# A change to a kernel

A Trainium2 kernel in raw Bass. Each change is traced through the code before it is run; then its result is given, and at the end why.

## The inputs

The reference program's inputs, by name, type and shape:

~~~text
x: float32 [16, 112, 256]
ctx_1024: float32 [16, 375, 256]
mask_Bx1xS2_ik1: int32 [16, 1, 375]
L0_xattn_Wq: float32 [256, 256]
L0_xattn_bq: float32 [256]
L0_xattn_Wk: float32 [256, 256]
L0_xattn_bk: float32 [256]
L0_xattn_Wv: float32 [256, 256]
L0_xattn_bv: float32 [256]
L0_xattn_Wo: float32 [256, 256]
L0_xattn_bo: float32 [256]
L0_xattn_g0: float32 [256]
L0_xattn_beta0: float32 [256]
L0_ffn_gate_w: float32 [256, 8]
L0_ffn_gate_b: float32 [8]
L0_ffn_rw1: float32 [8, 256, 512]
L0_ffn_rb1: float32 [8, 512]
L0_ffn_rw2: float32 [8, 256, 512]
L0_ffn_rb2: float32 [8, 512]
L0_ffn_rw3: float32 [8, 512, 256]
L0_ffn_rb3: float32 [8, 256]
L0_ffn_sw1: float32 [2, 256, 512]
L0_ffn_sb1: float32 [2, 512]
L0_ffn_sw2: float32 [2, 256, 512]
L0_ffn_sb2: float32 [2, 512]
L0_ffn_sw3: float32 [2, 512, 256]
L0_ffn_sb3: float32 [2, 256]
L1_xattn_Wq: float32 [256, 256]
L1_xattn_Wk: float32 [256, 256]
L1_xattn_Wv: float32 [256, 256]
L1_xattn_Wo: float32 [256, 256]
L1_ffn_W: float32 [256, 256]
L1_ffn_b: float32 [256]
L1_ffn_V_r: float32 [256, 32]
L1_ffn_C: float32 [256, 32]
~~~

## The kernel

This version passes the check below. Parts that the changes do not touch are left out, as marked.

~~~python
from contextlib import ExitStack
import concourse.bass as bass
from concourse import mybir
F32 = mybir.dt.float32
BF16 = mybir.dt.bfloat16
I32 = mybir.dt.int32
ALU = mybir.AluOpType
AX_X = mybir.AxisListType.X
ACT = mybir.ActivationFunctionType
P = 128
B, S, D = 16, 112, 256
K = 375
# ... lines 13 to 15 left out
C = D // P
G = 4
NG = B // G
GS = G * S
E, SE, H = 8, 2, 512
# ... lines 21 to 25 left out
DONE = tuple((2 * (i + 1) * GS + E * (P - 1)) // P for i in range(NG))
# ... lines 27 to 43 left out
def first_layer(nc, ctx, stages, then, dram, x_res, xh_moe, weight1, weight2, slots, expert_row, row_base, weights, mhalf, ps, bank, ident, ones, tiles_ready, scattered, new_semaphore, pool_semaphore, block):
    def sb(name, shape, dt=F32):
        return ctx.enter_context(nc.sbuf_tensor(name, shape, dt))
# ... lines 47 to 49 left out
    (ctxT, ctxn, mask_i, drop, keep, sc, scm, probs, pT, uT, qT, xhT, xh), (wk1, wv1, cT, ka, kr, va), (sw1, sw2, sw3, gluT) = stages
    add = drop
    GE = G * E
    given = gluT[:].rearrange("p m t -> p (m t)")
    wq_t, wk_t, wv_t, wo = (given[:, k * C * D:(k + 1) * C * D].rearrange("p (c n) -> p c n", c=C) for k in range(4))
    wqk = sb("wqk", [P, C, D])
# ... lines 56 to 62 stand in the diff
    bo_b = sb("bo_b", [S, D])
# ... lines 64 to 70 stand in the diff
    mv = sb("mv", [S, G, 2])
    rstd = sb("rstd", [S, G])
    cq = sb("cq", [S, G])
    nmx = sb("nmx", [S, G])
    mx = sb("mx", [S, G])
    rsum = sb("rsum", [S, G])
# ... lines 77 to 83 stand in the diff
    lower = sb("lower", [S, E, E])
    steps = sb("steps", [S, NT_E])
    tiles = sb("tiles", [S, NTILE])
    region = sb("region", [P, E])
    partition = sb("partition", [P, 1])
    zeros = sb("zeros", [P, D])
    logits = sb("logits", [S, G, E])
# ... lines 91 to 97 left out
    both = sb("both", [S, G, E])
# ... lines 99 to 120 left out
    moves = sb("moves", [S, 2, B])
    pad_f = sb("pad_f", [P, E])
    pads = sb("pads", [P, E], I32)
    s = {n: sem(n) for n in (
# ... lines 125 to 133 stand in the diff
    NORMS = {("x", 0): 0, ("x", 1): 1, ("a", 0): 2, ("h", 0): 3, ("x", 2): 4, ("a", 1): 5, ("h", 1): 6, ("x", 3): 7,
             ("a", 2): 8, ("h", 2): 9, ("a", 3): 10, ("h", 3): 11}
    TURNS = {("x", 0): 0, ("x", 1): 1, ("h", 0): 2, ("x", 2): 3, ("h", 1): 4, ("x", 3): 5, ("h", 2): 6, ("h", 3): 7}
    U = SE * HM
# ... lines 138 to 146 left out
    def _(sp):
# ... lines 148 to 175 left out
        sp.dma_start(wk1[:], dram["wk1_t"].rearrange("(c p) n -> p c n", p=P)).then_inc(s["wk1_in"], 16)
        sp.dma_start(wv1[:], dram["wv1_t"].rearrange("(c p) n -> p c n", p=P)).then_inc(s["wv1_in"], 16)
        load_context(0, 3)
        load_inputs(1)
# ... lines 180 to 186 stand in the diff
            sp.wait_ge(s["u_ps"], j + 1)
            sp.wait_ge(s["v_ps"], j + 1)
            load_context(1, j)
# ... lines 190 to 194 left out
        for dst, name in ((before, "before"), (iota, "iota"), (lower, "lower"), (steps, "steps"), (tiles, "tiles"), (region, "region"), (partition, "partition")):
            sp.dma_start(dst[:], dram[name]).then_inc(s["route_in"], 16)
        sp.wait_ge(s["zeros_ready"], 1)
        sp.dma_start(dram["xg"][E * REGION:ROWS, :].rearrange("(t p) d -> p t d", p=P),
                     zeros[:].unsqueeze(1).to_broadcast([P, E, D])).then_inc(s["idle_rows"], 16)
# ... lines 200 to 227 left out
    def _(pool):
        n = Count()
        def load_mask(b):
            pool.dma_start(mask_i[:, b % 2, :], dram["mask"][b].to_broadcast([S, K])).then_inc(s[f"mask_in{b % 2}"], 16)
        def mask(b):
# ... lines 233 to 240 left out
            pool.tensor_scalar(keep[:, j, :], drop[:, j, :], -1.0, 1.0, ALU.mult, ALU.add).then_inc(s["kept"], 1)
            pool.wait_ge(s["kept"], b + 1)
            pool.tensor_scalar(add[:, j, :], drop[:, j, :], NEG, None, ALU.mult).then_inc(s["keep_ready"], 1)
        def power(what, i):
            pool.wait_ge(s["mv_ready"], NORMS[what, i] + 1)
            pool.tensor_scalar(rstd[:], mv[:, :, 1], EPS, None, ALU.add).then_inc(s["pool"], 1)
            pool.wait_ge(s["pool"], n())
            pool.tensor_tensor(rstd[:], rstd[:], mhalf[:], ALU.pow).then_inc(s["rstd_ready"], 1)
        def add_bias(i):
            pool.wait_ge(s["sb3_ready"], 2)
            pool.wait_ge(s["xh1_ready"], (i + 1) * G)
            pool.tensor_tensor(x_res[:, i * G:(i + 1) * G, :], x_res[:, i * G:(i + 1) * G, :],
                               sb3_b[:, 0, :].unsqueeze(1).to_broadcast([S, G, D]), ALU.add).then_inc(s["sb3_added"], 1)
        pool.memset(ones[:], 1.0).then_inc(s["ones_ready"], 1)
# ... lines 255 to 264 left out
        pool.wait_ge(s["small_in"], 16 * 6)
        pool.tensor_tensor(sb3_b[:, 0, :], sb3_b[:, 0, :], sb3_b[:, 1, :], ALU.add).then_inc(s["sb3_ready"], 1)
        pool.wait_ge(s["sb3_ready"], 1)
        pool.tensor_scalar(sb3_b[:, 0, :], sb3_b[:, 0, :], 1.0 / SE, None, ALU.mult).then_inc(s["sb3_ready"], 1)
# ... lines 269 to 292 left out
        for j in range(G):
            pool.wait_ge(s["p12_ps"], (NG - 1) * U + j + 1)
# ... lines 295 to 297 left out
        for e in range(E):
            if e % 2 == 0:
                pool.wait_ge(s["p12_ps"], (NG - 1) * U + G + e // 2 + 1)
# ... lines 301 to 305 left out
    def _(v):
        V, done = nc.vector, s["dve"]
        n = Count()
        def mean_var(what, i, src):
# ... lines 310 to 312 left out
            for j in range(G):
# ... lines 314 to 316 left out
                else:
                    V.bn_aggr(mv[:, j, :], stat[:, j, :]).then_inc(s["mv_ready"], 1)
        def normalized(what, i, dst, sign):
            v.wait_ge(s["mv_ready"], NORMS[what, i] + 1)
            v.wait_ge(s["rstd_ready"], NORMS[what, i] + 1)
            for j in range(G):
                V.tensor_scalar(dst(j), x_res[:, i * G + j, :], mv[:, j, 0:1], rstd[:, j:j + 1],
                                ALU.subtract, ALU.mult).then_inc(sign, 1)
        def input_stats(i):
            v.wait_ge(s[f"x_in{i}"], 16)
            mean_var("x", i, lambda j: x_res[:, i * G + j, :])
        def input_normalized(i):
            if i:
# ... lines 330 to 342 stand in the diff
                                   ALU.add, ALU.mult).then_inc(s["s_read"], 1)
            v.wait_ge(s["s_read"], b + 1)
            V.tensor_tensor_reduce(out=scm[:, b % 2, :], in0=sc[:, b % 2, :], in1=add[:, j, :], scale=1.0,
                                   scalar=-3e38, op0=ALU.add, op1=ALU.max, accum_out=mx[:, j:j + 1]).then_inc(done, 1)
            v.wait_ge(done, n())
            V.tensor_scalar(nmx[:, j:j + 1], mx[:, j:j + 1], -1.0, None, ALU.mult).then_inc(s["max_ready"], 1)
# ... lines 349 to 353 left out
        def o_out(b):
# ... lines 355 to 359 left out
            V.scalar_tensor_tensor(o_sb[:, j, :], bank[7][0:S, D:2 * D], rrec[:, j:j + 1], bo_b[:],
                                   ALU.mult, ALU.add).then_inc(s["o_read"], 1)
        def output_stats(i):
            v.wait_ge(s["o_read"], i * G + G)
            mean_var("a", i, lambda j: o_sb[:, j, :])
        def centred(i):
            v.wait_ge(s["small_in"], 16 * 6)
            v.wait_ge(s["mv_ready"], NORMS["a", i] + 1)
            for j in range(G):
                V.scalar_tensor_tensor(o_sb[:, j, :], o_sb[:, j, :], mv[:, j, 0:1], g0_b[:], ALU.subtract, ALU.mult).then_inc(done, 1)
                n()
        def scaled(i, at):
            v.wait_ge(s["rstd_ready"], NORMS["a", i] + 1)
            for j in range(G):
                v.wait_ge(done, at - (G - 1 - j))
                V.scalar_tensor_tensor(o_sb[:, j, :], o_sb[:, j, :], rstd[:, j:j + 1], beta_b[:], ALU.mult, ALU.add).then_inc(done, 1)
                n()
        def added(i, at):
            for j in range(G):
                v.wait_ge(done, at - (G - 1 - j))
                V.tensor_tensor(x_res[:, i * G + j, :], x_res[:, i * G + j, :], o_sb[:, j, :], ALU.add).then_inc(done, 1)
# ... lines 381 to 384 left out
        def hidden_normalized(i):
            normalized("h", i, lambda j: xh_moe[:, i * G + j, :], s["xh1_ready"])
        def glu(i, m):
            v.wait_ge(s["silu_ready"], i * U + (m + 1))
            if i and m == 0:
                v.wait_ge(s["sh_ps"], i * G)
            V.scalar_tensor_tensor(gluT[:, m, :], bank[up_in(i, m)[1]][:, 0:GS], sb12[:, 1, m:m + 1], silu[:, m % 2, :],
                                   ALU.add, ALU.mult).then_inc(s["glu_ready"], 1)
        def shared_out(i, j):
            b = i * G + j
            v.wait_ge(s["sb3_added"], i + 1)
            v.wait_ge(s["sh_ps"], b + 1)
            V.scalar_tensor_tensor(x_res[:, b, :], bank[j % 2][0:S, 0:D], 1.0 / SE, x_res[:, b, :], ALU.mult, ALU.add).then_inc(s["sh_read"], 1)
# ... lines 398 to 406 left out
        def wide(ap):
            return ap.unsqueeze(2).to_broadcast([S, G, E])
        def over_tokens(ap):
# ... lines 410 to 416 stand in the diff
            V.tensor_tensor(gates[:], logits[:], wide(top[:]), ALU.subtract).then_inc(s["sub_ready"], 1)
        def gates_weighted(i):
            v.wait_ge(s["exp_ready"], i + 1)
# ... lines 420 to 423 left out
            V.tensor_tensor(gates[:], gates[:], wide(top[:]), ALU.mult).then_inc(done, 1)
            n()
        def chosen(i, weight, one):
# ... lines 427 to 432 left out
            V.tensor_scalar(hit[:], hit[:], -float(E), float(E), ALU.mult, ALU.add).then_inc(done, 1)
            v.wait_ge(done, n())
            V.tensor_tensor(cand[:], hit[:], over_tokens(iota[:]), ALU.add).then_inc(done, 1)
# ... lines 436 to 438 left out
            V.tensor_tensor(one, over_tokens(iota[:]), wide(index[:]), ALU.is_equal).then_inc(done, 1)
            n()
        def first_out(i):
            v.wait_ge(done, n.now())
            V.scalar_tensor_tensor(gates[:].rearrange("p b e -> p (b e)"), one1[:, i * G:(i + 1) * G, :].rearrange("p b e -> p (b e)"), -2.0,
                                   gates[:].rearrange("p b e -> p (b e)"), ALU.mult, ALU.add).then_inc(done, 1)
# ... lines 445 to 448 left out
        def slotted(i):
# ... lines 450 to 454 left out
            for j in range(G):
                v.wait_ge(done, n())
                V.tensor_tensor(run[:, j + 1, :], run[:, j, :], bank[6][:, GE + j * E:GE + (j + 1) * E], ALU.add).then_inc(done, 1)
            V.tensor_tensor(slot[:], bank[6][0:S, 0:GE].rearrange("p (b e) -> p b e", e=E), run[0:S, 0:G, :], ALU.add).then_inc(s["pos_read"], 1)
# ... lines 459 to 461 left out
            for k, one in enumerate((one1, one2)):
                V.tensor_tensor(cand[:], one[:, group, :], slot[:], ALU.mult).then_inc(done, 1)
# ... lines 464 to 473 left out
        def tiles_counted():
            V.memset(upto[:, 0, :], 0.0).then_inc(done, 1)
            v.wait_ge(done, n())
            V.tensor_tensor(over[:], counts[:].rearrange("p g e -> p (g e)").unsqueeze(2).to_broadcast([S, SEG, NT_E]),
                            steps[:].unsqueeze(1).to_broadcast([S, SEG, NT_E]), ALU.is_gt).then_inc(done, 1)
# ... lines 479 to 485 left out
            V.tensor_tensor(prod[:], lower[:].unsqueeze(1).to_broadcast([S, NG, E, E]),
                            ntile[:].unsqueeze(2).to_broadcast([S, NG, E, E]), ALU.mult).then_inc(done, 1)
# ... lines 488 to 490 left out
            V.tensor_tensor(first[:, 0:SEG].rearrange("p (g e) -> p g e", e=E), before_e[:],
                            before_g[:, 0:NG].unsqueeze(2).to_broadcast([S, NG, E]), ALU.add).then_inc(done, 1)
# ... lines 493 to 495 left out
        def segments_begun():
            v.wait_ge(done, n.now())
            V.tensor_tensor(started[:], tiles[:].unsqueeze(2).to_broadcast([S, NTILE, SEG]),
                            first[:, 1:].unsqueeze(1).to_broadcast([S, NTILE, SEG]), ALU.is_ge).then_inc(done, 1)
# ... lines 500 to 502 left out
        def experts_of_tiles():
            V.tensor_reduce(wraps[:], started[:, :, E - 1::E], axis=AX_X, op=ALU.add).then_inc(done, 1)
            n()
            V.scalar_tensor_tensor(row_of[:], upto[:, 0:NG, :], float(P), region[0:S, :].unsqueeze(1).to_broadcast([S, NG, E]),
                                   ALU.mult, ALU.add).then_inc(done, 1)
            v.wait_ge(done, n())
            V.scalar_tensor_tensor(expert_f[:], wraps[:], -float(E), begun[:], ALU.mult, ALU.add).then_inc(done, 1)
            V.scalar_tensor_tensor(at_first[:, 0:SEG], first[:, 0:SEG], -float(P), row_of[:].rearrange("p g e -> p (g e)"),
                                   ALU.mult, ALU.add).then_inc(done, 1)
            V.tensor_scalar(at_first[:, SEG:], first[:, SEG:], -float(P), float(E * REGION), ALU.mult, ALU.add).then_inc(done, 1)
# ... lines 513 to 517 left out
        def rows_of_tiles():
            v.wait_ge(done, n.now())
            V.tensor_tensor(started[:], started[:], jump[:].unsqueeze(1).to_broadcast([S, NTILE, SEG]), ALU.mult).then_inc(done, 1)
# ... lines 521 to 523 left out
        def moves_of_tiles():
            v.wait_ge(done, n.now())
            V.scalar_tensor_tensor(base_f[:], tiles[:], float(P), base_f[:], ALU.mult, ALU.add).then_inc(done, 1)
            v.wait_ge(done, n())
            V.tensor_copy(row_base[:], base_f[0:1, :]).then_inc(tiles_ready, 1)
            V.scalar_tensor_tensor(shift[:], tiles[:], float(P), base_f[:], ALU.mult, ALU.subtract).then_inc(done, 1)
            n()
        def tiles_behind(k):
            v.wait_ge(done, n.now())
            V.tensor_tensor(behind, slot_f[:, k, :].unsqueeze(2).to_broadcast([S, B, NTILE]),
                            base_f[:].unsqueeze(1).to_broadcast([S, B, NTILE]), ALU.subtract).then_inc(done, 1)
            v.wait_ge(done, n())
            V.scalar_tensor_tensor(within, behind, float(P), shift[:].unsqueeze(1).to_broadcast([S, B, NTILE]),
                                   ALU.is_lt, ALU.mult).then_inc(done, 1)
            n()
        def slots_of_outputs(k):
            v.wait_ge(done, n.now())
            V.scalar_tensor_tensor(within, behind, 0.0, within, ALU.is_ge, ALU.mult).then_inc(done, 1)
# ... lines 542 to 546 left out
            V.tensor_copy(slots[:, k, :], moves[:, k, :]).then_inc(done, 1)
            n()
        input_stats(0)
        v.wait_ge(s["bias_in"], 32)
# ... lines 551 to 557 stand in the diff
        input_normalized(0)
        v.wait_ge(s["fold_ps"], 2)
        V.tensor_copy(wvo[:, 0, :], bank[2][:, 0:D])
# ... lines 561 to 568 stand in the diff
        scores(1)
        v.wait_ge(s["fold_ps"], 4)
        V.tensor_copy(bo_b[:], bank[2][0:S, D:2 * D]).then_inc(s["folded"], 1)
        scores(2)
        v.wait_ge(s["folded"], 4)
        u_out(0)
        scores(3)
# ... lines 576 to 588 left out
        output_stats(0)
        centred(0)
        at = n.now()
        scaled(0, at)
# ... lines 593 to 601 stand in the diff
            scores(i * G + 2)
            u_out(i * G)
            scores(i * G + 3)
            o_out(i * G)
# ... lines 606 to 644 left out
            hidden_normalized(i)
            if i + 1 < NG:
                keys(b + 1)
                shared_out(i - 1, 1)
# ... lines 649 to 654 stand in the diff
        gates_weighted(i)
        chosen(i, weight1, one1)
        first_out(i)
        chosen(i, weight2, one2)
# ... lines 659 to 689 left out
    def _(a):
        A = nc.scalar.activation
        a.dma_start(wq_t, dram["wq_t"].rearrange("(c p) n -> p c n", p=P)).then_inc(s["qk_in"], 16)
        a.dma_start(cols[:], dram["qkv_bias"]).then_inc(s["bias_in"], 16)
        a.dma_start(bo_row[:], dram["bo"].rearrange("(o n) -> o n", o=1)).then_inc(s["bias_in"], 16)
        a.dma_start(ident[:], dram["identity"]).then_inc(s["ident_in"], 16)
        def turned_over(what, i, dst):
            for c in range(C):
                a.wait_ge(s["T_ps"], TURNS[what, i] * C + (c + 1))
                A(dst[:, c, :], bank[6 + c][:, 0:GS], ACT.Copy).then_inc(s["T_ready"], 1)
        def queries(i):
# ... lines 701 to 709 stand in the diff
            A(probs[:, b % 2, :], scm[:, b % 2, :], ACT.Exp, bias=nmx[:, j:j + 1], accum_out=rsum[:, j:j + 1]).then_inc(s["p_ready"], 1)
        def p_out(b):
            a.wait_ge(s["pT_ps"], b + 1)
            if b >= 2:
                a.wait_ge(s["u_ps"], b - 1)
            A(pT[:, b % 2, :], bank[6][0:KC, 0:NKC * S], ACT.Copy).then_inc(s["pT_ready"], 1)
        def silus(i, m):
            a.wait_ge(s["p12_ps"], i * U + (m + 1))
            if i or m >= 2:
                a.wait_ge(s["glu_ready"], i * U + (m - 1))
            A(silu[:, m % 2, :], bank[up_in(i, m)[0]][:, 0:GS], ACT.Silu, bias=sb12[:, 0, m:m + 1]).then_inc(s["silu_ready"], 1)
        def keys(b):
# ... lines 722 to 724 left out
            A(ka[:, b % 2, 0, :, :], ps[:, 2:4, 0:KP], ACT.Copy).then_inc(s["k1_ready"], 1)
        def values(b):
# ... lines 727 to 730 left out
            A(va[0:KC, b % 2, 0:2, :, 0:HD], bank[lo][0:KC, :].rearrange("p (c h d) -> p c h d", c=2, d=HD), ACT.Copy)
            A(va[0:KC, b % 2, 2, :, 0:HD], bank[hi][0:KC, 0:D].rearrange("p (h d) -> p h d", d=HD), ACT.Copy).then_inc(s["v_ready"], 1)
        turned_over("x", 0, xhT)
        a.wait_ge(s["folded"], 3)
# ... lines 735 to 752 left out
        a.wait_ge(s["small_in"], 16 * 6)
        def gates_up(i):
            a.wait_ge(s["sub_ready"], i + 1)
            A(gates[:], gates[:], ACT.Exp).then_inc(s["exp_ready"], 1)
        for i in range(1, NG):
            if i == 1:
                turned_over("x", i, xhT)
# ... lines 760 to 766 stand in the diff
            exps(i * G + 2)
            p_out(i * G + 1)
            exps(i * G + 3)
# ... lines 770 to 787 left out
            if i + 1 < NG:
                for b in range(i * G + 1, (i + 1) * G):
                    keys(b)
                    if b == i * G + 2:
                        turned_over("x", i + 1, xhT)
                    elif b == i * G + 3:
                        queries(i + 1)
# ... lines 795 to 801 stand in the diff
        silus(NG - 1, 0)
        keys(15)
        for m in range(1, U):
# ... lines 805 to 808 left out
    def _(t):
        mm = nc.tensor.matmul
        def turn_over(what, i, src):
            for c in range(C):
                for j in range(G):
                    last = nc.tensor.transpose(bank[6 + c][:, j * S:(j + 1) * S], src(j)[:, c * P:(c + 1) * P], ident[0:S, 0:S])
                last.then_inc(s["T_ps"], 1)
        def inputs_over(i):
            if i:
                t.wait_ge(s["o_read"], i * G)
            t.wait_ge(s["xh_ready"], (i + 1) * G)
            turn_over("x", i, lambda j: xh[:, j, :])
        def inputs_in(i):
            t.wait_ge(s["T_ready"], TURNS["x", i] * C + C)
            if i:
                t.wait_ge(s["s_read"], i * G)
            else:
                t.wait_ge(s["folded"], 1)
            for m in range(C):
                if i == 0 and m == 1:
                    t.wait_ge(s["folded"], 3)
# ... lines 830 to 861 stand in the diff
            t.wait_ge(s["pT_ready"], b)
            for k in range(NKC):
                last = nc.tensor.transpose(bank[6][0:KC, k * S:(k + 1) * S], probs[:, b % 2, k * KC:(k + 1) * KC], ident[0:S, 0:S])
            last.then_inc(s["pT_ps"], 1)
        def u(b):
# ... lines 867 to 869 left out
            for m in range(C):
                for k in range(NKC):
                    last = mm(bank[7][:, m * S:(m + 1) * S], ctxn[:, j, k, m * P:(m + 1) * P], pT[:, b % 2, k * S:(k + 1) * S],
                              start=k == 0, stop=k == NKC - 1)
            last.then_inc(s["u_ps"], 1)
        def o(b):
            t.wait_ge(s["uT_ready"], b + 1)
            for c in range(C):
                last = mm(bank[7][0:S, D:2 * D], uT[:, b % 2, c * S:(c + 1) * S], wvo[:, c, :], start=c == 0, stop=c == C - 1)
            last.then_inc(s["o_ps"], 1)
        def up(i, m):
            if m == 0:
                t.wait_ge(s["shared_in"], 48)
                t.wait_ge(s["sh_read"], i * G)
# ... lines 884 to 888 left out
            elif m > 1:
                t.wait_ge(s["glu_ready"], i * U + (m if i < NG - 1 and m == U - 1 else m - 1))
            e, h = divmod(m, HM)
            for k, w in enumerate((sw1, sw2)):
                for c in range(C):
                    last = mm(bank[up_in(i, m)[k]][:, 0:GS], w[:, e, c, h * P:(h + 1) * P], x1T[:, c, :], start=c == 0, stop=c == C - 1)
            last.then_inc(s["p12_ps"], 1)
        def down(i, j):
            b = i * G + j
            if j < 2:
                t.wait_ge(s["glu_ready"], i * U + U)
            else:
                t.wait_ge(s["sh_read"], b - 1)
            for m in range(U):
                e, h = divmod(m, HM)
                last = mm(bank[j % 2][0:S, 0:D], gluT[:, m, j * S:(j + 1) * S], sw3[:, e, h, :], start=m == 0, stop=m == U - 1)
            last.then_inc(s["sh_ps"], 1)
        def context_T(b):
            return ctxT[:, b, :, :] if b < G else cT[:, (b - G) % 3, :, :]
        def keys(b):
# ... lines 909 to 915 left out
            for m in range(C):
                for c in range(C):
                    last = mm(ps[:, 2 + m, 0:KP], wk1[:, c, m * P:(m + 1) * P], context_T(b)[:, c, :], start=c == 0, stop=c == C - 1)
            last.then_inc(s["k_ps"], 1)
        def values(b):
# ... lines 921 to 924 left out
            for k in range(NKC):
                for c in range(C):
                    last = mm(bank[values_in(b)[k // 2]][0:KC, (k % 2) * D:(k % 2 + 1) * D], context_T(b)[:, c, k * KC:(k + 1) * KC],
                              wv1[:, c, :], start=c == 0, stop=c == C - 1)
            last.then_inc(s["v_ps"], 1)
        def positions(i):
            t.wait_ge(s["both_ready"], i + 1)
            row = both[:].rearrange("p b e -> p (b e)")
            mm(bank[6][0:S, 0:GE], before[:], row, start=True, stop=True)
            mm(bank[6][:, GE:2 * GE], ones[0:S, :], row, start=True, stop=True).then_inc(s["pos_ps"], 1)
        t.wait_ge(s["qk_in"], 16 * 2)
        for c in range(C):
            for k in range(C):
                last = mm(bank[c][:, 0:D], wq_t[:, k, c * P:(c + 1) * P], wk_t[:, k, :], start=k == 0, stop=k == C - 1)
        last.then_inc(s["fold_ps"], 1)
        t.wait_ge(s["vo_in"], 16 * 2)
        for c in range(C):
            for k in range(C):
                last = mm(bank[2 + c][:, 0:D], wv_t[:, k, c * P:(c + 1) * P], wo[:, k, :], start=k == 0, stop=k == C - 1)
        last.then_inc(s["fold_ps"], 1)
        t.wait_ge(s["ident_in"], 16)
        inputs_over(0)
        t.wait_ge(s["bias_in"], 32)
# ... lines 948 to 965 stand in the diff
        p_T(0)
        scores(2)
        u(0)
        p_T(1)
        scores(3)
        t.wait_ge(s["folded"], 4)
# ... lines 972 to 989 left out
        values(3)
        for i in range(1, NG):
            b = i * G
# ... lines 993 to 1007 stand in the diff
            p_T(b + 1)
            scores(b + 3)
            o(b)
# ... lines 1011 to 1027 left out
            t.wait_ge(s["glu_ready"], (i - 1) * U + 6)
# ... lines 1029 to 1049 left out
                if b + 3 < NV:
                    values(b + 3)
        i = NG - 1
        t.wait_ge(s["o_read"], B)
# ... lines 1054 to 1060 stand in the diff
        keys(14)
        down(i - 1, 3)
        up(i, 0)
        keys(15)
# ... lines 1065 to 1068 left out
        t.wait_ge(s["sh_read"], B)
# ... lines 1070 to 1075 left out
def routed_experts(nc, tensors, dram, expert_row, row_base, weights, weights_in, ps, bank, ident, always, tiles_ready, scattered, new_semaphore, pool_semaphore):
# ... lines 1077 to 1080 left out
    s = {n: sem("c_" + n) for n in (
        "rows_in0", "rows_in1", "rT_ps", "rT_ready", "p1_ps", "p2_ps", "h1_ready", "silu_ready", "h2_ready",
        "glu_ready", "y_ps", "y_ready", "bias_in0", "bias_in1", "w1_ready", "w2_ready")}
# ... lines 1084 to 1099 left out
    def gpsimd(pool, beside):
        pool.wait_ge(tiles_ready, 2)
        pool.wait_ge(scattered, 16 * (2 * B + E))
        def load_bias(n):
            e = pool.value_load(expert_row[0:1, n:n + 1], min_val=0, max_val=E - 1)
            pool.dma_start(rb3[:, n % 2, :], dram["rb3"][bass.ds(e, 1), :].to_broadcast([P, D])).then_inc(s[f"rb3_in{n % 2}"], 16)
# ... lines 1106 to 1115 left out
    def vector(v, beside):
        V = nc.vector
        def by_block(at):
            return at.rearrange("p (m t) -> p m t", m=HM)
        def bias(q, k):
            return rb12[:, q, k * HM:(k + 1) * HM].unsqueeze(2).to_broadcast([P, HM, P])
        def front(n):
# ... lines 1123 to 1125 left out
            V.tensor_tensor(by_block(h1[:, q, :]), by_block(bank[1 + 2 * q]), bias(q, 0), ALU.add).then_inc(s["h1_ready"], 1)
# ... lines 1127 to 1129 left out
            V.tensor_tensor(by_block(h2[:, q, :]), by_block(bank[2 + 2 * q]), bias(q, 1), ALU.add).then_inc(s["h2_ready"], 1)
            v.wait_ge(s["silu_ready"], n + 1)
            v.wait_ge(s["h2_ready"], n + 1)
            V.tensor_tensor(h2[:, q, :], h1[:, q, :], h2[:, q, :], ALU.mult).then_inc(s["glu_ready"], 1)
# ... lines 1134 to 1146 left out
    def scalar(a, beside):
        A = nc.scalar.activation
        def rowsT_out(n):
            a.wait_ge(s["rT_ps"], n + 1)
            A(rowsT[:, n % 2, :], bank[0][:, 0:C * P], ACT.Copy).then_inc(s["rT_ready"], 1)
        def silu(n):
            a.wait_ge(s["h1_ready"], n + 1)
            A(h1[:, n % 2, :], h1[:, n % 2, :], ACT.Silu).then_inc(s["silu_ready"], 1)
        def expert_of(n):
            return a.value_load(expert_row[0:1, n:n + 1], min_val=0, max_val=E - 1)
        def weights_out(n, e, k):
            if n:
                a.wait_ge(s[("p1_ps", "p2_ps")[k]], n)
            A(w12[:, k, :, :], (rw1, rw2)[k][:, e, :, :], ACT.Copy).then_inc(s[("w1_ready", "w2_ready")[k]], 1)
# ... lines 1161 to 1180 left out
    def tensor(t, beside):
        mm = nc.tensor.matmul
        def rows_T(n):
# ... lines 1184 to 1187 left out
            for c in range(C):
                last = nc.tensor.transpose(bank[0][:, c * P:(c + 1) * P], rows[:, q, c * P:(c + 1) * P], ident[:])
# ... lines 1190 to 1192 left out
        def up(n):
            q = n % 2
            t.wait_ge(s["rT_ready"], n + 1)
            for k, (ready, sign) in enumerate((("w1_ready", "p1_ps"), ("w2_ready", "p2_ps"))):
                t.wait_ge(s[ready], n + 1)
                for m in range(HM):
                    block = slice(m * P, (m + 1) * P)
                    for c in range(C):
                        last = mm(bank[1 + 2 * q + k][:, block], w12[:, k, c, block], rowsT[:, q, c * P:(c + 1) * P], start=c == 0, stop=c == C - 1)
                last.then_inc(s[sign], 1)
        def down(n, e):
            q = n % 2
            t.wait_ge(s["glu_ready"], n + 1)
            if n:
                t.wait_ge(s["y_ready"], n)
            for m in range(HM):
                last = mm(bank[6][:, 0:D], h2[:, q, m * P:(m + 1) * P], rw3[:, e, m, :], start=m == 0, stop=m == HM - 1)
# ... lines 1210 to 1226 left out
def second_layer(nc, tensors, first, routed, dram, out, x_res, weight1, weight2, slots, mhalf, ps, bank, ident, new_semaphore, pool_semaphore):
# ... lines 1228 to 1230 left out
    ((cT_1, cT_2, kst_1, vt, qst_1, kst_2, kst_3, va, pT, outT, heads, xhL, mxh, mr, mparts, mT, rec),
     (wq1, wo1, wf, vrT, cfT, bf_b, identb, stat, mv, rstd, yg, xh, xhT, qa, qr, kst_0, qst_0, wv1, cT_0)) = tensors
    kst, qst, cT = (kst_0, kst_1, kst_2, kst_3), (qst_0, qst_1), (cT_0, cT_2, cT_1)
    s = {n: new_semaphore("d_" + n) for n in (
        "weights_in", "wf_ps", "wf_ready", "identb_ready", "below_ready", "scaled", "added", "mixed", "xh_ready",
# ... lines 1236 to 1265 left out
    for use in pair_uses():
# ... lines 1267 to 1356 left out
    def add_bias(pool, i):
        pool.wait_ge(s["xh_ready"], (NORMS["f", i] + 1) * G)
        pool.wait_ge(s["weights_in"], 16 * 6)
        at = x_res[:, i * G:(i + 1) * G, :]
        nc.gpsimd.tensor_tensor(at, at, bf_b[:].unsqueeze(1).to_broadcast([S, G, D]), ALU.add).then_inc(s["bf_added"], 1)
    def rstd_of(pool, n, norm, js=slice(0, G)):
        pool.wait_ge(s["mv_ready"], MV + norm + 1)
        pool.tensor_scalar(rstd[:, js], mv[:, js, 1], EPS, None, ALU.add).then_inc(s["pool"], 1)
        pool.wait_ge(s["pool"], n())
        pool.tensor_tensor(rstd[:, js], rstd[:, js], mhalf[:, js], ALU.pow).then_inc(s["rstd_ready"], 1)
# ... lines 1367 to 1420 left out
    def mean_var(v, n, i, js=slice(0, G)):
# ... lines 1422 to 1424 left out
        for j in range(js.start, js.stop):
# ... lines 1426 to 1428 left out
            else:
                v.bn_aggr(mv[:, j, :], stat[:, j, :]).then_inc(s["mv_ready"], 1)
    def normalized(v, i, norm, js=slice(0, G)):
        v.wait_ge(s["mv_ready"], MV + norm + 1)
        v.wait_ge(s["rstd_ready"], MV + norm + 1)
        for j in range(js.start, js.stop):
            v.tensor_scalar(xh[:, j, :], x_res[:, i * G + j, :], mv[:, j, 0:1], rstd[:, j:j + 1],
                            ALU.subtract, ALU.mult).then_inc(s["xh_ready"], 1)
    def combined(v, i, j):
        b = i * G + j
        v.wait_ge(s[f"y_in{j}"], (i + 1) * 32)
        for k, w in enumerate((weight1, weight2)):
            if k:
                v.wait_ge(s["mixed"], 2 * b + 1)
            v.scalar_tensor_tensor(x_res[:, b, :], yg[:, j, k, :], w[:, b:b + 1], x_res[:, b, :], ALU.mult, ALU.add).then_inc(s["mixed"], 1)
    def vector_beside(v, n, m):
        if m == 13:
            v.tensor_copy(identb[:], ident[:]).then_inc(s["identb_ready"], 1)
# ... lines 1447 to 1457 left out
    def vector(v, n):
        V, done = nc.vector, s["dve"]
# ... lines 1460 to 1463 left out
        def negated_parts(b):
# ... lines 1465 to 1468 left out
            V.tensor_scalar(mparts[:, slot, 0, :], mxh[:], -1.0, None, ALU.mult).then_inc(s["m_ready"], 1)
            v.wait_ge(s["m_ready"], base + 1)
            V.scalar_tensor_tensor(mr[:, slot, :], mxh[:], -1.0, mparts[:, slot, 0, :], ALU.mult, ALU.subtract).then_inc(s["m_ready"], 1)
# ... lines 1472 to 1480 left out
        def finish(b):
# ... lines 1482 to 1485 left out
            V.tensor_tensor(heads[:, b, :].rearrange("p (h d) -> p h d", d=HD), out_ps[:, :, 0:HD],
                            rec[:].unsqueeze(2).to_broadcast([S, NH, HD]), ALU.mult).then_inc(s["heads_ready"], 1)
# ... lines 1488 to 1496 left out
        def bias_added(js):
            v.wait_ge(s["xh_ready"], NORMS["f", NG - 1] * G + js.stop)
            v.wait_ge(s["weights_in"], 16 * 6)
            at = x_res[:, (NG - 1) * G + js.start:(NG - 1) * G + js.stop, :]
            V.tensor_tensor(at, at, bf_b[:].unsqueeze(1).to_broadcast([S, js.stop - js.start, D]), ALU.add).then_inc(s["bl_added"], 1)
# ... lines 1502 to 1572 left out
    def query_out(a, i, m, at):
        a.wait_ge(s["q_ps"], i * C + (m + 1))
        if m == 0 and i:
            a.wait_ge(s["q3_ready"], i)
        nc.scalar.activation(qr[:, m, :], at[:, 0:GS], ACT.Copy, scale=0.25).then_inc(s["q1_ready"], 1)
    def chunk_out(a, what, i, c, at):
        a.wait_ge(s["T_ps"], TN + TURNS[what, i] * C + (c + 1))
        nc.scalar.activation(xhT[:, c, :], at[:, 0:GS], ACT.Copy).then_inc(s["T_ready"], 1)
# ... lines 1581 to 1589 left out
    def scalar_beside(a, m):
        if m == 3:
            a.wait_ge(first["sh_read"], B)
# ... lines 1593 to 1601 left out
        elif m == 8:
            a.dma_start(bf_b[:], dram["bf"].rearrange("(o n) -> o n", o=1).to_broadcast([S, D])).then_inc(s["weights_in"], 16)
# ... lines 1604 to 1620 left out
    def scalar(a):
        A = nc.scalar.activation
        def late_values(b):
# ... lines 1624 to 1626 left out
            A(va[:, b - NV, 2, :, 0:HD], bank[hi][0:KC, 0:D].rearrange("p (h d) -> p h d", d=HD), ACT.Copy).then_inc(s["v_ready"], 1)
# ... lines 1628 to 1630 left out
        def ahead_turned(k, banks):
            for c in range(C):
                a.wait_ge(s["T_ps"], TAIL + k + c + 1)
                A(xhL[:, c, 0:AHEAD.stop * S], banks[c][:, 0:AHEAD.stop * S], ACT.Copy).then_inc(s["T_ready"], 1)
        def last_turned(k):
            a.wait_ge(s["T_ps"], TAIL + k + 1)
# ... lines 1637 to 1737 left out
    def tensor(t):
        mm = nc.tensor.matmul
# ... lines 1740 to 1766 left out
        def scores(b, g):
            i, j = divmod(b, G)
            for k in range(2):
                h = 2 * g + k
                last = mm(pair_bank(("score", b, g), k)[0:S, 0:K], qst[i % 2][0:DEPTH, h, j * S:(j + 1) * S], kst[b % 4][0:DEPTH, h, 0:K], start=True, stop=True)
            last.then_inc(s["s_ps"], 1)
# ... lines 1773 to 1963 left out
def build_program(nc, dram, outs):
    with ExitStack() as ctx, ExitStack() as semaphores:
        def sb(name, shape, dt=F32):
            return ctx.enter_context(nc.sbuf_tensor(name, shape, dt))
# ... lines 1968 to 1971 left out
        ps = ctx.enter_context(nc.psum_tensor("ps", [P, 8, 512], F32))
        bank = [ps[:, k, :] for k in range(8)]
        ident = sb("ident", [P, P])
        ones = sb("ones", [P, P])
# ... lines 1976 to 1984 left out
        dram = dict(dram)
# ... lines 1986 to 2068 left out
    dram = {name[3:]: nc.dram_tensor(name, a.shape, mybir.dt.from_np(a.dtype), kind="ExternalInput").ap()
            for name, a in arrays.items()}
# ... lines 2071 to 2074 left out
~~~

## The check

Each version is built for the chip and then run in the instruction-level simulator with its race detector on. The run must end, and the outputs must be finite and agree with the reference within bounds. A version can fail by a data race, a semaphore race, a deadlock, NaN or inf, wrong values, a read of memory that it has not written, or a refusal by the build. The simulator fills memory that was never written with NaN and refuses most reads of bytes that still belong to an earlier tile.

## Change 1, to the kernel above

~~~diff
--- before.py
+++ after.py
@@ -56,7 +56,7 @@
     wvo = sb("wvo", [P, C, D])
     cols = sb("cols", [P, 3, C])
     bqk = sb("bqk", [P, C])
-    wqbk = sb("wqbk", [P, C])
+    wqbk = sb("wqbk", [S, D])
     rep = sb("rep", [P, 2, C, S])
     cb = sb("cb", [S, 1])
     bo_row = sb("bo_row", [1, D])
@@ -64,7 +64,7 @@
     g0_b = sb("g0_b", [S, D])
     beta_b = sb("beta_b", [S, D])
     gw = sb("gw", [P, C, E])
-    gb = sb("gb", [E, 1])
+    gb = sb("gb", [S, E])
     sb12 = sb("sb12", [P, 2, SE * HM])
     sb3_b = sb("sb3_b", [S, SE, D])
     stat = sb("stat", [S, G, 6])
@@ -77,7 +77,6 @@
     rrec = sb("rrec", [S, G])
     o_sb = sb("o_sb", [S, G, D])
     x1T = sb("x1T", [P, C, GS])
-    lg_row = sb("lg_row", [E, GS])
     silu = sb("silu", [P, 2, GS])
     iota = sb("iota", [S, E])
     before = sb("before", [S, S])
@@ -125,9 +124,9 @@
         "qk_in", "bias_in", "vo_in", "ident_in", "x_in0", "x_in1", "x_in2", "x_in3", "small_in", "wk1_in", "wv1_in", "shared_in", "route_in",
         "ctx_in0", "ctx_in1", "ctx_in2", "ctx_in3", "cT_in0", "cT_in1", "cT_in2", "k_out0", "k_out1", "v_out0", "v_out1",
         "rw_in", "zeros_ready", "idle_rows", "pads_ready", "ones_ready", "dve", "pool", "rep_ready", "fold_ps", "folded", "sb3_ready",
-        "mv_ready", "rstd_ready", "xh_ready", "xh1_ready", "T_ps", "T_ready", "q_ps", "q_ready", "c_ps", "c_read",
+        "mv_ready", "rstd_ready", "xh_ready", "xh1_ready", "T_ps", "T_ready", "q_ps", "q_ready", "offsets_ready",
         "s_ps", "s_read", "keep_ready", "kept", "max_ready", "p_ready", "pT_ps", "pT_ready", "u_ps", "uT_ready", "o_ps", "o_read",
-        "lr_ps", "lr_ready", "l_ps", "l_read", "p12_ps", "silu_ready", "glu_ready", "sh_ps", "sh_read", "sb3_added",
+        "l_ps", "l_read", "p12_ps", "silu_ready", "glu_ready", "sh_ps", "sh_read", "sb3_added",
         "k_ps", "k1_ready", "k_read", "k2_ready", "k3_ready", "v_ps", "v_ready", "va_ready",
         "sub_ready", "exp_ready", "both_ready", "pos_ps", "pos_read", "slots_ready")}
     s.update({n: pool_semaphore(n) for n in ("mask_in0", "mask_in1")})
@@ -180,7 +179,7 @@
         for dst, name in ((g0_b, "g0"), (beta_b, "beta0")):
             sp.dma_start(dst[:], dram[name].rearrange("(o n) -> o n", o=1).to_broadcast([S, D])).then_inc(s["small_in"], 16)
         sp.dma_start(gw[:], dram["gate_w"].rearrange("(c p) n -> p c n", p=P)).then_inc(s["small_in"], 16)
-        sp.dma_start(gb[:], dram["gate_b"].rearrange("(e o) -> e o", o=1)).then_inc(s["small_in"], 16)
+        sp.dma_start(gb[:], dram["gate_b"].rearrange("(o e) -> o e", o=1).to_broadcast([S, E])).then_inc(s["small_in"], 16)
         sp.dma_start(sb12[:], dram["sb12"]).then_inc(s["small_in"], 16)
         sp.dma_start(sb3_b[:], dram["sb3"].rearrange("(o e) n -> o e n", o=1).to_broadcast([S, SE, D])).then_inc(s["small_in"], 16)
         for j in range(G):
@@ -330,13 +329,15 @@
                 v.wait_ge(s["T_ps"], (TURNS["x", i - 1] + 1) * C)
             normalized("x", i, lambda j: xh[:, j, :], s["xh_ready"])
         def offsets(i):
-            v.wait_ge(s["c_ps"], i + 1)
-            V.tensor_scalar(cq[:], bank[7][0:S, 0:G], cb[:, 0:1], None, ALU.add).then_inc(s["c_read"], 1)
-            v.wait_ge(s["c_read"], i + 1)
+            v.wait_ge(s["xh_ready"], (i + 1) * G)
+            for j in range(G):
+                V.tensor_tensor_reduce(out=o_sb[:, j, :], in0=xh[:, j, :], in1=wqbk[:], scale=1.0, scalar=cb[:, 0:1],
+                                       op0=ALU.mult, op1=ALU.add, accum_out=cq[:, j:j + 1]).then_inc(s["offsets_ready"], 1)
         def scores(b):
             j = b % G
             v.wait_ge(s["s_ps"], b + 1)
             v.wait_ge(s["keep_ready"], b + 1)
+            v.wait_ge(s["offsets_ready"], b + 1)
             if b >= 2:
                 v.wait_ge(s["p_ready"], b - 1)
             V.scalar_tensor_tensor(sc[:, b % 2, :], bank[4 + b % 2][0:S, 0:K], cq[:, j:j + 1], keep[:, j, :],
@@ -410,7 +411,7 @@
             return ap.unsqueeze(1).to_broadcast([S, G, E])
         def gates_below_top(i):
             v.wait_ge(s["l_ps"], i + 1)
-            V.tensor_copy(logits[:], bank[7][0:S, 0:GE].rearrange("p (g e) -> p g e", g=G)).then_inc(s["l_read"], 1)
+            V.tensor_tensor(logits[:], bank[7][0:S, 0:GE].rearrange("p (g e) -> p g e", g=G), over_tokens(gb[:]), ALU.add).then_inc(s["l_read"], 1)
             v.wait_ge(s["l_read"], i + 1)
             V.tensor_reduce(top[:], logits[:], axis=AX_X, op=ALU.max).then_inc(done, 1)
             v.wait_ge(done, n())
@@ -551,7 +552,7 @@
         v.wait_ge(s["ones_ready"], 1)
         for k in range(2):
             for c in range(C):
-                V.tensor_scalar(rep[:, k, c, :], ones[:, 0:S], cols[:, 2 * k, c:c + 1], None, ALU.mult).then_inc(s["rep_ready"], 1)
+                V.tensor_scalar(rep[:, k, c, :], ones[:, 0:S], cols[:, 1 + k, c:c + 1], None, ALU.mult).then_inc(s["rep_ready"], 1)
         v.wait_ge(s["fold_ps"], 1)
         V.tensor_scalar(wqk[:, 0, :], bank[0][:, 0:D], 1.0 / 16, None, ALU.mult)
         V.tensor_scalar(wqk[:, 1, :], bank[1][:, 0:D], 1.0 / 16, None, ALU.mult).then_inc(s["folded"], 1)
@@ -561,8 +562,8 @@
         V.tensor_copy(wvo[:, 1, :], bank[3][:, 0:D]).then_inc(s["folded"], 1)
         v.wait_ge(s["fold_ps"], 3)
         V.tensor_scalar(bqk[:], bank[5][:, GS:GS + C], 1.0 / 16, None, ALU.mult)
-        V.tensor_scalar(wqbk[:], bank[5][:, GS + C:GS + 2 * C], 1.0 / 16, None, ALU.mult)
-        V.tensor_scalar(cb[:], bank[5][0:S, GS + 2 * C:GS + 2 * C + 1], 1.0 / 16, None, ALU.mult).then_inc(s["folded"], 1)
+        V.tensor_scalar(cb[:], bank[5][0:S, GS + C:GS + C + 1], 1.0 / 16, None, ALU.mult)
+        V.tensor_scalar(wqbk[:], bank[5][0:S, 0:D], 1.0 / 16, None, ALU.mult).then_inc(s["folded"], 1)
         v.wait_ge(s["folded"], 3)
         offsets(0)
         scores(0)
@@ -593,9 +594,9 @@
         at = n.now()
         added(0, at)
         hidden_stats(0)
+        offsets(1)
         hidden_normalized(0)
         for i in range(1, NG):
-            offsets(i)
             scores(i * G)
             scores(i * G + 1)
             gates_below_top(i - 1)
@@ -649,6 +650,7 @@
                 shared_out(i - 1, 2)
                 keys(b + 2)
                 shared_out(i - 1, 3)
+                offsets(i + 1)
                 keys(b + 3)
         i = NG - 1
         gates_below_top(i)
@@ -701,9 +703,6 @@
             for m in range(C):
                 a.wait_ge(s["q_ps"], i * C + (m + 1))
                 A(qT[:, m, :], bank[4 + m][:, 0:GS], ACT.Identity, bias=bqk[:, m:m + 1]).then_inc(s["q_ready"], 1)
-        def gates_in_rows(i):
-            a.wait_ge(s["lr_ps"], i + 1)
-            A(lg_row[:], bank[6][0:E, 0:GS], ACT.Identity, bias=gb[:, 0:1]).then_inc(s["lr_ready"], 1)
         def exps(b):
             j = b % G
             a.wait_ge(s["max_ready"], b + 1)
@@ -760,7 +759,6 @@
                 queries(i)
             turned_over("h", i - 1, x1T)
             exps(i * G)
-            gates_in_rows(i - 1)
             exps(i * G + 1)
             p_out(i * G)
             gates_up(i - 1)
@@ -795,7 +793,6 @@
                     if b < NV:
                         values(b)
         turned_over("h", NG - 1, x1T)
-        gates_in_rows(NG - 1)
         gates_up(NG - 1)
         keys(13)
         keys(14)
@@ -830,32 +827,24 @@
                 for c in range(C):
                     last = mm(bank[4 + m][:, 0:GS], wqk[:, c, m * P:(m + 1) * P], xhT[:, c, :], start=c == 0, stop=c == C - 1)
                 last.then_inc(s["q_ps"], 1)
-            for j in range(G):
-                for c in range(C):
-                    last = mm(bank[7][0:S, j:j + 1], xhT[:, c, j * S:(j + 1) * S], wqbk[:, c:c + 1], start=c == 0, stop=c == C - 1)
-            last.then_inc(s["c_ps"], 1)
         def scores(b):
             i, j = divmod(b, G)
             t.wait_ge(s[f"ctx_in{j}"], (i + 1) * 48)
             if b >= 2:
                 t.wait_ge(s["s_read"], b - 1)
             for c in range(C):
+                t.wait_ge(s["q_ready"], i * C + c + 1)
                 last = mm(bank[4 + b % 2][0:S, 0:K], qT[:, c, j * S:(j + 1) * S], ctxT[:, j, c, 0:K], start=c == 0, stop=c == C - 1)
             last.then_inc(s["s_ps"], 1)
         def hidden_over(i):
-            t.wait_ge(s["c_read"], min(i + 2, NG))
             t.wait_ge(s["xh1_ready"], (i + 1) * G)
             turn_over("h", i, lambda j: xh_moe[:, i * G + j, :])
         def gated(i):
             t.wait_ge(s["T_ready"], TURNS["h", i] * C + C)
             t.wait_ge(s["small_in"], 16 * 6)
-            for c in range(C):
-                last = mm(bank[6][0:E, 0:GS], gw[:, c, :], x1T[:, c, :], start=c == 0, stop=c == C - 1)
-            last.then_inc(s["lr_ps"], 1)
-        def gates_over(i):
-            t.wait_ge(s["lr_ready"], i + 1)
             for j in range(G):
-                last = nc.tensor.transpose(bank[7][0:S, j * E:(j + 1) * E], lg_row[0:E, j * S:(j + 1) * S], ident[0:E, 0:E])
+                for c in range(C):
+                    last = mm(bank[7][0:S, j * E:(j + 1) * E], x1T[:, c, j * S:(j + 1) * S], gw[:, c, :], start=c == 0, stop=c == C - 1)
             last.then_inc(s["l_ps"], 1)
         def p_T(b):
             t.wait_ge(s["p_ready"], b + 1)
@@ -948,18 +937,15 @@
         for c in range(C):
             for k in range(C):
                 mm(bank[5][:, GS + c:GS + c + 1], wk_t[:, k, c * P:(c + 1) * P], cols[:, 0, k:k + 1], start=k == 0, stop=k == C - 1)
-        for c in range(C):
-            for k in range(C):
-                mm(bank[5][:, GS + C + c:GS + C + c + 1], wq_t[:, k, c * P:(c + 1) * P], cols[:, 1, k:k + 1], start=k == 0, stop=k == C - 1)
         t.wait_ge(s["rep_ready"], 2 * C)
         for k in range(C):
-            last = mm(bank[5][0:S, GS + 2 * C:GS + 2 * C + 1], rep[:, 0, k, :], cols[:, 1, k:k + 1], start=k == 0, stop=k == C - 1)
+            mm(bank[5][0:S, GS + C:GS + C + 1], rep[:, 0, k, :], cols[:, 0, k:k + 1], start=k == 0, stop=k == C - 1)
+        for k in range(C):
+            last = mm(bank[5][0:S, 0:D], rep[:, 0, k, :], wq_t[:, k, :], start=k == 0, stop=k == C - 1)
         last.then_inc(s["fold_ps"], 1)
         inputs_in(0)
-        t.wait_ge(s["q_ready"], C)
         scores(0)
         scores(1)
-        t.wait_ge(s["c_read"], 1)
         for k in range(C):
             mm(bank[2][0:S, D:2 * D], rep[:, 1, k, :], wo[:, k, :], start=k == 0, stop=False)
         mm(bank[2][0:S, D:2 * D], ones[0:1, 0:S], bo_row[:], start=False, stop=True).then_inc(s["fold_ps"], 1)
@@ -993,15 +979,13 @@
             if i == 1:
                 inputs_over(i)
                 inputs_in(i)
-            t.wait_ge(s["q_ready"], i * C + C)
-            scores(b)
             if i == 1:
                 keys(b)
+            scores(b)
             hidden_over(i - 1)
             scores(b + 1)
             gated(i - 1)
             scores(b + 2)
-            gates_over(i - 1)
             p_T(b)
             t.wait_ge(s["l_read"], i)
             u(b)
@@ -1054,7 +1038,6 @@
         t.wait_ge(s["pos_read"], i)
         hidden_over(i)
         gated(i)
-        gates_over(i)
         down(i - 1, 1)
         positions(i)
         down(i - 1, 2)
~~~

### Trace

1. The hunks, in order.
- `wqbk` becomes [S, D] and `gb` becomes [S, E]; `lg_row` goes.
- `c_ps`, `c_read`, `lr_ps`, `lr_ready` go; `offsets_ready` comes.
- The `gb` DMA becomes a broadcast.
- `offsets` becomes four `tensor_tensor_reduce` over `xh`, writing `o_sb` and `cq`; `scores` waits on `offsets_ready`.
- `gates_below_top` adds `gb` to bank 7.
- `rep` takes columns 1 and 2 of `cols`; the bank 5 evacuation is rearranged.
- `offsets(1)` moves before `hidden_normalized(0)`, and `offsets(i + 1)` to the end of each group.
- `gates_in_rows` and `gates_over` go; `gated` writes bank 7 directly.
- The `c` matmuls go, `q_ready` is waited per chunk, `hidden_over` loses `c_read`, the bank 5 fold changes, and `keys(b)` moves before `scores(b)` at i = 1.

2. Space and DMA. `wqbk` grows from 8 to 1024 bytes per partition, `gb` from 4 to 32, and `lg_row` releases 448·4 = 1792, before padding; use falls. The `gb` load is still one `small_in` increment of 16, so `16 * 6` holds.

3. Bank 5 fold. `GS` is 448. `bqk` uses columns 448–449, `cb` column 450, `wqbk` columns 0–255; all lie within 512. Each group runs start to stop before the next opens. Does a later start destroy earlier results? The Trainium skill's PSUM page says the first-matmul flag clears bits and not data, so finished columns survive. The increment to `fold_ps` 3 sits on the last matmul, and matmuls complete in program order.

4. Fold values. `rep[:, 0]` now replicates `cols[:, 1]`. `cb` is then the product of columns 1 and 0, symmetric with the old product of 0 and 1. `wqbk[s, n]` = sum of `cols[:, 1]` times `wq_t[:, k, n]`, the old vector laid along the free dimension on every one of 112 partitions. `rep[:, 1]` is `cols[:, 2]` as before. `t.wait_ge(s["rep_ready"], 2 * C)` covers all four writes. The values agree.

5. Bank 5 reuse. Vector reads it for `bqk`, `cb`, `wqbk`, the last raising `folded` to 3. Tensor writes bank 5 in `inputs_in(0)` at m = 1, behind `t.wait_ge(s["folded"], 3)`; m = 0 goes to bank 4. Vector runs as a strict FIFO, so the two reads ahead precede that increment. Vector itself waits `folded` 3 before `offsets(0)`, so `cb` and `wqbk` are visible.

6. Bank 2. The removed `c_read` wait stood before the `bo` matmuls into bank 2 columns 256–511. Could they collide with the `wvo` copy from bank 2? Tensor has already waited `folded` 3 in `inputs_in(0)`, and the copies raised it to 2. This is closed.

7. The new vector instruction: `in0=xh[:, j, :]` and `in1=wqbk[:]`, both [112, 256] fp32 in SBUF at partition 0, with `cb[:, 0:1]` a [112, 1] operand from partition 0. The vector page allows a per-partition scalar. `scores` uses the same builder with `scalar=-3e38` and max, which makes the scalar the reduction's starting value; with add the result is `cb` plus the dot product, as needed. Whether this builder accepts a pointer there is not stated by the Trainium skill; this is the residual risk.

8. `offsets_ready` counts. Calls for i = 0, 1, 2, 3 raise it to 4, 8, 12, 16. `scores(0)` waits 1, `scores(4)` waits 5 after `offsets(1)`, `scores(15)` waits 16 after `offsets(3)` in trip i = 2. The last call is inside `if i + 1 < NG`, so no i = 4.

9. Does `offsets(i + 1)` find `xh` written, rather than wait for a later vector instruction? It waits `xh_ready` at (i + 2)·4. The order in `NORMS` puts x1 before a0 and x2 after h0 but before a1, and `mv` is a single buffer, so x2 must be normalized before the stats of a1, hence before `hidden_normalized(1)`. `offsets(2)` follows that. x3 (7) comes after h1 (6) and before a2 (8); printed lines after `hidden_normalized(1)` hold only keys, shared outputs and offsets, so x3 does not overwrite `xh` before `offsets(2)` reads it. The exact `input_normalized` lines are left out.

10. `cq` and `o_sb`. `scores(7)` reads `cq` and vector waits `s_read` 8 before `offsets(2)` rewrites it. `offsets` uses `o_sb` as scratch; `added(i)` has finished reading it before the hidden stats can be right. The later `o_out(b)` follows `o_ps`, which descends through `u`, `p_T`, `exps` and `max_ready` from `scores(b)`, which waited on the scratch writer's semaphore. No stale scratch replaces an attention row.

11. Query chunks. At b = 0 or 4 the c = 0 matmul writes bank 4 after `q_ready` i·2 + 1, when scalar has read bank 4; scalar may still read bank 5, a different bank. c = 1 waits i·2 + 2, so the next score may write bank 5. Rewriting `qT` needs `q_ps` from the next `inputs_in`, which waits `s_read` i·4. These are ordered.

12. Bank 7 under `hidden_over(i - 1)`. The lost wait also proved that vector had passed `o_out`. `xh1_ready` at i·4 proves it too: `hidden_normalized` follows `output_stats`, which waits `o_read`. The bank 7 reads by scalar for x are covered by `T_ready` in `inputs_in`. At the first group, `u(0)` meets bank 7 only after that same wait.

13. `gated`. `T_ready` for h proves scalar has read banks 6 and 7; then 112×8 products land in columns 0–31 from `x1T` and `gw`. `p_T(b)` may write bank 6, whose last reader was that scalar copy. `u(b)` waits `l_read`. Vector's add has one PSUM input and `gb`, whose DMA `centred(0)` waited for with `small_in`. The expression equals the old bias followed by transpose.

14. Cycle check at i = 1. Tensor issues `keys(4)` before `scores(4)`. Its waits and the homes of vector and scalar `keys(3)` are left out. `values(3)` stands before the loop on tensor, and nothing printed makes the evacuation of key block 3 wait for score 4. Gates: vector `scores(5)`, then `l_ps`; tensor `scores(5)`, then `gated`; scalar turns h before `exps(4)`. No cycle appears.

15. Weighing: no race, wrong count or stale read was found. The riskiest new access is `offsets` writing `o_sb` and reading `xh` ahead of time; `v.wait_ge(s["xh_ready"], (i + 1) * G)` for `xh`, the hidden stats coming only after `added(i)` has finished (step 10) for `o_sb`, and the `offsets_ready` wait in `scores` for what follows close it. Remaining doubts are the pointer scalar and hidden `keys` waits. The forecast is a pass.

Verdict before the run: it passes the check (chance of passing: 77 in 100).

### Result

The version passed the check. It also gave the right result on a Trainium2 chip.

## Why change 1 passed

A near version failed with a data race:

~~~text
PsumBankConflict: PSUM bank conflict (core 0): PE WRITE(ps) and the earlier DVE READ(ps) both use PSUM bank 3, partitions 0-31, and nothing orders them: the earlier instruction is DVE instruction #20 and engine PE is only synchronized with DVE instructions through #18.
Prior Instruction I-2621 : DVE TensorCopy out=[dt.float32@wvo_set+256:[[512, 128], [1, 256]]] in=[dt.float32@ps_set+1536:[[4096, 128], [1, 256]]]  update:S[folded]++1
[cut]
~~~

From that version to this one:

~~~diff
--- before.py
+++ after.py
@@ -564,5 +564,5 @@
         V.tensor_scalar(bqk[:], bank[5][:, GS:GS + C], 1.0 / 16, None, ALU.mult)
         V.tensor_scalar(cb[:], bank[5][0:S, GS + C:GS + C + 1], 1.0 / 16, None, ALU.mult)
-        V.tensor_scalar(wqbk[:], bank[3][0:S, D:2 * D], 1.0 / 16, None, ALU.mult).then_inc(s["folded"], 1)
+        V.tensor_scalar(wqbk[:], bank[5][0:S, 0:D], 1.0 / 16, None, ALU.mult).then_inc(s["folded"], 1)
         v.wait_ge(s["folded"], 3)
         offsets(0)
@@ -942,5 +942,5 @@
             mm(bank[5][0:S, GS + C:GS + C + 1], rep[:, 0, k, :], cols[:, 0, k:k + 1], start=k == 0, stop=k == C - 1)
         for k in range(C):
-            last = mm(bank[3][0:S, D:2 * D], rep[:, 0, k, :], wq_t[:, k, :], start=k == 0, stop=k == C - 1)
+            last = mm(bank[5][0:S, 0:D], rep[:, 0, k, :], wq_t[:, k, :], start=k == 0, stop=k == C - 1)
         last.then_inc(s["fold_ps"], 1)
         inputs_in(0)
~~~

The easiest place to break is the bank that receives the new 256-column fold of `wqbk`. PE writes it early, having waited on loads, on `xh_ready` 4 and on `rep_ready` 4, but not on `folded` 2, which marks the end of the `wvo` copies.

The near version wrote `bank[3][0:S, D:2 * D]`. The message names DVE's read of `ps_set+1536`, which is 3 × 512, so bank 3, columns 0 to 255: the `wvo[:, 1, :]` copy, instruction #20. PE was synchronized only through #18, likely the last `xh` normalization. Disjoint columns did not help. By the PSUM skill page, two engines collide on one bank and quadrant whatever the columns, and the message reports just that bank and partitions 0-31.

The passing version writes `bank[5][0:S, 0:D]`. Among the printed lines no engine reads bank 5 earlier: the first folds use banks 0 to 3 and the turns of x use 6 and 7. Its first readers are the `bqk`, `cb` and `wqbk` evacuations, behind `v.wait_ge(s["fold_ps"], 3)`. PE next writes bank 5 in `inputs_in(0)` at m = 1, behind `t.wait_ge(s["folded"], 3)`, and the last evacuation supplies that third increment. Columns 0 to 255, 448 to 449 and 450 do not overlap, and a later start clears bits, not data.

The trace in hindsight. Steps 3 to 5 carry the result: 448 = 4 × 112, the column ranges are disjoint, and `folded` 3 guards the next write to bank 5. They check the reuse afterwards, but never ask whether some engine could still be reading the chosen bank before the fold writes it, which is the fault of the near version; step 15 instead ranks `o_sb` and `xh` as riskiest. Step 7's doubt is settled: `scalar=cb[:, 0:1]` is accepted and gives the right result in the simulator and on the chip. Steps 9, 10 and 14 lean on left-out lines (`input_normalized`, the wait inside the hidden stats, the `keys` waits); the pass found no race or deadlock there.

To carry over. When a fold's result is moved into another PSUM bank, check that the writer waits for every other engine's earlier read of that bank in the same quadrants, even at disjoint columns, as well as that the next write there waits for the new reads.
